# A change to a kernel

A Trainium2 kernel in raw Bass. Each change is traced through the code before it is run; then its result is given, and at the end why.

## The kernel

This version passes the check below. Parts that the changes do not touch are left out, as marked.

~~~python
import concourse.bass as bass
from concourse import mybir
from contextlib import ExitStack
P = 128
NEG_INF = 1e16
SLOPE = 0.01
# ... lines 7 to 15 stand in the diff
    B, N, K = x.shape
    HEADS, _, D = wh.shape
    T = N // P
    NM = l0_w.shape[0] // K
    CB = 8
    CHUNKS = B // CB
    PAIRS = CB // 2
    BK = CB * K
    ctx = ExitStack()
    with ctx:
        def sb(name, shape, dt=F32):
            return ctx.enter_context(nc.sbuf_tensor(name, shape, dt))
        def sem(name):
            return ctx.enter_context(nc.semaphore(name))
        bank = [ctx.enter_context(nc.psum_tensor(f"bank{i}", [P, 512], F32)) for i in range(8)]
        ident = sb("ident", [P, P])
        adj_raw = sb("adj_raw", [P, T, N])
        neg_adj = sb("neg_adj", [P, T, N])
        adj_t = sb("adj_t", [P, T, N])
        l0_raw = sb("l0_raw", [P, NM, K])
# ... lines 36 to 43 stand in the diff
        xs = sb("xs", [P, B, T, K])
        xb = sb("xb", [P, 2, CB, T, K])
        hn = sb("hn", [P, 2, T, CB, K])
        sq = sb("sq", [P, T, CB, K])
        ln_sum = sb("ln_sum", [P, CB * T])
        ln_mean = sb("ln_mean", [P, CB * T])
        ln_var = sb("ln_var", [P, CB * T])
# ... lines 51 to 61 stand in the diff
        nmax = sb("nmax", [P, 2, T])
# ... lines 63 to 70 stand in the diff
        m_u = sb("m_u", [P, T, N])
        m_msk = sb("m_msk", [P, T, N])
        m_nv = sb("m_nv", [P, T, N])
        m_nmax = sb("m_nmax", [P, T])
        m_dd = sb("m_dd", [P, T, N])
        m_pt = sb("m_pt", [P, T, N])
# ... lines 77 to 83 stand in the diff
        s_ident0 = sem("ident_zeroed")
        s_const = sem("constants_ready")
        s_w_mix = sem("conv_weights_steps")
        s_negadj = sem("neg_adj_ready")
        s_adj_tp = sem("adj_transposed")
        s_adj_t = sem("adj_t_in_sbuf")
        s_ln = sem("layernorm_step_vector")
        s_ln_m = sem("layernorm_mean")
        s_ln_sq = sem("layernorm_squares")
        s_ln_std = sem("layernorm_std")
        s_hn = sem("layernorm_ready")
        s_xb = sem("residual_with_bias")
        s_pt = sem("pairs_transposed")
        s_pt_sb = sem("pairs_in_sbuf")
# ... lines 98 to 109 stand in the diff
        h_nv = sem("head_masked_max_done")
        h_dd = sem("head_shifted_scores")
        h_st = sem("head_shifted_transposed")
# ... lines 113 to 122 stand in the diff
        m_hv_s = sem("mix_values_in_sbuf")
        m_sc = sem("mix_scores_done")
        m_us = sem("mix_scores_weighted")
        m_mk = sem("mix_mask_done")
        m_nvs = sem("mix_masked_max_done")
        m_dds = sem("mix_shifted_scores")
        m_st = sem("mix_shifted_transposed")
        m_pts = sem("mix_exp_done")
        m_av = sem("mix_applied")
        m_rss = sem("mix_reciprocal")
        m_os_first = sem("mix_output_read_out")
        m_os = sem("mix_output_steps")
        m_y = sem("mix_output_ready")
        s_out = sem("outputs_stored")
        s_apart = sem("apart")
        def slot(b, p, lag):
            q = p - lag
            g = b
            if q < 0:
                q += len(SLOTS)
                g = b - 1
            if SLOTS[q] == MIX:
                g = g - 1
            if type(g) is int and not 0 <= g < B:
                return None
            return SLOTS[q], g
        def heads(h, g):
            return g * HEADS + (h + 1)
        def mixes(g):
            return g + 2
        def rounds(eng, engine, body, mix_sems):
            for s in mix_sems:
                eng.sem_inc(s, 1)
            body(0)
            with nc.Fori(1, B, engines=[engine]) as b:
                body(b)
            body(B)
        def apart(eng):
            eng.sem_inc(s_apart, 1)
        block = ctx.enter_context(nc.Block())
        @block.sync
        def _(sp):
            xv = x.rearrange("b (p t) k -> p b (t k)", t=T)
            xd = xs[:, :, :, :].rearrange("p b t k -> p b (t k)")
            sp.dma_start(adj_raw[:, :, :], adj.rearrange("(p t) m -> p t m", t=T)).then_inc(s_ld_adj, 16)
            for c in range(CHUNKS):
                sp.dma_start(xd[:, c * CB:(c + 1) * CB, :], xv[:, c * CB:(c + 1) * CB, :]).then_inc(s_ld_x[c], 16)
            ov = out.rearrange("b (p t) k -> p b (t k)", t=T)
            def store(g):
                sp.wait_ge(m_y, g + 1)
                sp.dma_start(ov[:, bass.ds(g, 1), :], xd[:, bass.ds(g, 1), :]).then_inc(s_out, 16)
            with nc.Fori(0, B, engines=[mybir.EngineType.SP]) as g:
                store(g)
            sp.wait_ge(s_out, 16 * B)
        @block.gpsimd
        def _(pool):
            lw = l0_w.rearrange("(m k) o -> k m o", k=K)
# ... lines 180 to 198 stand in the diff
                    pool.wait_ge(s_x1, T * (c - 1))
                pool.tensor_tensor(xb[:, c % 2, :, :, :].rearrange("p b t k -> p (b t) k"),
# ... lines 201 to 209 stand in the diff
                    if h == MIX:
                        pool.wait_ge(m_nvs, mixes(g))
                        apart(pool)
                        for t in range(T):
                            last = pool.tensor_scalar(m_dd[:, t, :], m_nv[:, t, :], -1.0, m_nmax[:, t:t + 1],
                                                      ALU.mult, ALU.add)
                        last.then_inc(m_dds, 1)
                        continue
                    pool.wait_ge(h_nv, heads(h, g))
                    if not (type(g) is int and heads(h, g) <= 2):
                        pool.wait_ge(h_st, heads(h, g) - 2)
                    apart(pool)
                    for t in range(T):
# ... lines 223 to 229 stand in the diff
                act.wait_ge(s_ln, 4 * n + 2)
                act.activation(sq[:, :, :, :], hn[:, n % 2, :, :, :], ACT.Square).then_inc(s_ln_sq, 1)
                act.wait_ge(s_ln, 4 * n + 3)
                act.activation(ln_std[:, :], ln_var[:, :], ACT.Sqrt, scale=1.0 / K, bias=eps[:, :]).then_inc(s_ln_std, 1)
            def adj_copy():
                act.wait_ge(s_adj_tp, 1)
                act.activation(adj_t[:, :, :].rearrange("p t n -> p (t n)"), bank[0][:, :], ACT.Copy).then_inc(s_adj_t, 1)
            def conv_act(c):
                for i in range(2):
                    act.wait_ge(s_pt, 2 * c + i + 1)
                    if c >= 1 and i == 0:
                        act.wait_ge(s_cm, 3 * T * c)
                    act.activation(pair_t[:, 2 * i:2 * i + 2, :].rearrange("p a n -> p (a n)"), bank[i][:, :],
                                   ACT.Copy).then_inc(s_pt_sb, 1)
                for t in range(T):
                    act.wait_ge(s_cm, 3 * T * c + t + 1)
                    act.activation(conv_c[:, t, :], bank[2 + t][:, :], ACT.Copy).then_inc(s_cm_sb, 1)
                for t in range(T):
                    act.wait_ge(s_cm, 3 * T * c + T + t + 1)
                    act.activation(conv_d[:, t, :], bank[4 + t][:, :], ACT.Copy).then_inc(s_cm_sb, 1)
            act.wait_ge(s_const, 5)
            adj_copy()
            ln_act(0)
            ln_act(1)
            for c in range(CHUNKS):
# ... lines 255 to 280 stand in the diff
                            act.wait_ge(m_st, mixes(g))
                            act.activation(m_pt[:, :, :].rearrange("p t n -> p (t n)"), ST[:, :], ACT.Exp).then_inc(m_pts, 1)
                        else:
                            act.wait_ge(h_st, heads(h, g))
                            if not (type(g) is int and heads(h, g) <= 2):
                                act.wait_ge(h_av, heads(h, g) - 2)
                            act.activation(pt[:, h % 2, :, :].rearrange("p t n -> p (t n)"), ST[:, :], ACT.Exp)\
                               .then_inc(h_pt, 1)
                    if av is not None and av[0] != MIX:
# ... lines 290 to 310 stand in the diff
            for r in range(2):
                q = slice(r * K, (r + 1) * K)
# ... lines 313 to 318 stand in the diff
                                         adj_raw[:, t, :].rearrange("p (q s) -> p s q", s=T), -1.0, None, ALU.mult)
            last.then_inc(s_negadj, 1)
            def layernorm(n, c):
                src = xs[:, c * CB:(c + 1) * CB, :, :].rearrange("p b t k -> p t b k")
                dst = hn[:, n % 2, :, :, :].rearrange("p t b k -> p (t b) k")
                sqv = sq[:, :, :, :].rearrange("p t b k -> p (t b) k")
                def wide(a):
                    return a[:, :].unsqueeze(2).broadcast_to([P, CB * T, K])
                dve.tensor_reduce(ln_sum[:, :].rearrange("p (t b) -> p t b", t=T), src, AX.X, ALU.add).then_inc(s_ln, 1)
                dve.wait_ge(s_ln, 4 * n + 1)
                dve.tensor_scalar(ln_mean[:, :], ln_sum[:, :], 1.0 / K, None, ALU.mult).then_inc(s_ln_m, 1)
                dve.wait_ge(s_ln_m, n + 1)
                dve.tensor_tensor(hn[:, n % 2, :, :, :], src,
                                  wide(ln_mean).rearrange("p (t b) k -> p t b k", t=T), ALU.subtract).then_inc(s_ln, 1)
                dve.wait_ge(s_ln_sq, n + 1)
                dve.tensor_reduce(ln_var[:, :], sqv, AX.X, ALU.add).then_inc(s_ln, 1)
# ... lines 335 to 341 stand in the diff
                    dve.wait_ge(s_pt, 2 * (c - 1))
                layernorm(c, c)
            first_norm(0)
            first_norm(1)
            for c in range(CHUNKS):
                for t in range(T):
                    dve.wait_ge(s_cm, 3 * T * c + 2 * T + t + 1)
                    dve.wait_ge(s_xb, c + 1)
                    dve.tensor_tensor(xs[:, c * CB:(c + 1) * CB, t, :],
                                      bank[6 + t][:, :].rearrange("p (b k) -> p b k", b=CB),
# ... lines 352 to 362 stand in the diff
                dve.tensor_scalar(msk_, u_, 0.0, NEG_INF, ALU.is_equal, ALU.mult).then_inc(s_m, 1)
                dve.wait_ge(s_m, count)
                apart(dve)
                for t in range(T):
                    q = slice(t * N, (t + 1) * N)
                    last = dve.tensor_tensor_reduce(nv_[:, q], msk_[:, q], u_[:, q], 1.0, 3e38, ALU.add, ALU.min,
                                                    nmax_[:, t:t + 1])
# ... lines 370 to 419 stand in the diff
                            weigh(SC[:, :], *flat, m_nmax, m_us, m_mk, m_nvs, mixes(g))
                        else:
                            dve.wait_ge(h_sc, heads(h, g))
                            if not (type(g) is int and heads(h, g) <= 2):
# ... lines 424 to 429 stand in the diff
            pe.wait_ge(s_const, 5)
            pe.wait_ge(s_ld_adj, 16)
            for s in range(T):
                for t in range(T):
                    last = pe.transpose(bank[0][:, s * N + t * P:s * N + (t + 1) * P],
                                        adj_raw[:, t, s:N:T], ident[:, :])
            last.then_inc(s_adj_tp, 1)
            def conv(c):
                pe.wait_ge(s_hn, c + 1)
                for i in range(2):
# ... lines 440 to 443 left out
                    for a in range(2):
                        for t in range(T):
                            g = 2 * (2 * i + a)
                            last = pe.transpose(bank[i][:, a * N + t * P:a * N + (t + 1) * P],
                                                hn[:, c % 2, t, g:g + 2, :].rearrange("p b k -> p (b k)"), ident[:, :])
                    last.then_inc(s_pt, 1)
                for step, (source, w) in enumerate([(None, 2), (conv_c, 1), (conv_d, 0)]):
                    for t in range(T):
                        out_bank = bank[2 + 2 * step + t]
                        if step < 2 and c >= 1:
                            pe.wait_ge(s_cm_sb, 2 * T * (c - 1) + T * step + t + 1)
                        if step == 2 and c >= 1:
                            pe.wait_ge(s_x1, T * (c - 1) + t + 1)
                        if source is not None:
                            pe.wait_ge(s_cm_sb, 2 * T * c + T * step)
                            for m in range(T):
                                pe.matmul(out_bank[:, :], adj_t[:, m, t * P:(t + 1) * P], source[:, m, :],
                                          start=(m == 0), stop=False, skip_group_check=True)
                        for a in range(PAIRS):
                            if step == 0:
                                pe.wait_ge(s_pt_sb, 2 * c + a // 2 + 1)
                            if step == 0 and c == 0:
                                pe.wait_ge(s_w_mix, 3)
                            last = pe.matmul(out_bank[:, a * P:(a + 1) * P], pair_t[:, a, t * P:(t + 1) * P],
                                             conv_w[:, w, :], start=(source is None and a == 0),
                                             stop=(a == PAIRS - 1), skip_group_check=True)
# ... lines 470 to 487 stand in the diff
                    user = slot(b, p, back)
                    if user is not None and user[0] == MIX:
                        pe.wait_ge(s_mix, mixes(user[1]))
                    elif user is not None:
                        pe.wait_ge(s_head, heads(*user))
# ... lines 493 to 507 stand in the diff
                        pe.wait_ge(m_dds if mix else h_dd, mixes(g) if mix else heads(h, g))
                        free(b, p, LAG_ST, h_pt, m_pts)
                        src = m_dd if mix else dd[:, h % 2, :, :]
                        for s in range(T):
                            for t in range(T):
                                last = pe.transpose(ST[:, s * N + t * P:s * N + (t + 1) * P],
                                                    src[:, t, s * P:(s + 1) * P], ident[:, :])
                        last.then_inc(m_st if mix else h_st, 1)
# ... lines 516 to 559 stand in the diff
                                  start=(h == 0), stop=(h == HEADS - 1), skip_group_check=True).then_inc(h_wo, 1)
            rounds(pe, mybir.EngineType.PE, attend, [m_tr, m_sc, m_st, m_av])
_INS = ["x", "adj", "L0_gnn_weight", "L0_gnn_bias", "L1_gnn_Wh", "L1_gnn_bh", "L1_gnn_W_out", "L1_gnn_b_out"]
_OUTS = [((32, 256, 64), "float32")]
def kernel(**inputs):
    import numpy as _np
    import concourse.bacc as _bacc
    from concourse import mybir as _mybir
    from concourse.bass_utils import run_bass_kernel_spmd as _run
    nc = _bacc.Bacc("TRN2", target_bir_lowering=False, num_devices=1)
# ... lines 570 to 574 left out
    for i, (shape, dtype) in enumerate(_OUTS):
# ... lines 576 to 581 left out
~~~

## The check

Each version is built for the chip and then run in the instruction-level simulator with its race detector on. The run must end, and the outputs must be finite and agree with the reference within bounds. A version can fail by a data race, a semaphore race, a deadlock, NaN or inf, wrong values, a read of memory that it has not written, or a refusal by the build. The simulator fills memory that was never written with NaN and refuses most reads of bytes that still belong to an earlier tile. The race detector takes semaphore waits and drains, with what follows from them, as order. Queue order serves between TensorE's matmuls and transposes, except in the row-tile case below; on another engine it does not order a compute instruction's write after an earlier compute instruction's read, whatever the distance. It also counts as data races, when nothing orders them, two engines on one PSUM bank and 32-partition quadrant, reads included; two matmuls from different row tiles of one tiling mode into one bank and quadrant; and two Pool instructions in which different Q7 cores both read or both write the same 16 partitions, the cores being counted from each operand's start partition. A wait on an engine's compute instruction covers its earlier compute instructions. Most reads of SBUF or PSUM bytes last written under another tensor's name are refused, padding included.

## Change 1, to the kernel above

~~~diff
--- before.py
+++ after.py
@@ -7,9 +7,10 @@
 EPS = 1e-5
 MIX = "mix"
 SLOTS = [0, 1, 2, 3, 4, MIX, 5, 6, 7]
-LAG_ST, LAG_AV, LAG_CT, LAG_WO = 2, 3, 4, 5
+LAG_ST, LAG_AV, LAG_ZT, LAG_WO = 2, 3, 4, 5
 def graph_block(nc, x, adj, l0_w, l0_b, wh, bh, w_out, b_out, out):
     F32 = mybir.dt.float32
+    F32R = mybir.dt.float32r
     ALU = mybir.AluOpType
     ACT = mybir.ActivationFunctionType
     AX = mybir.AxisListType
@@ -36,8 +37,13 @@
         l0_sum = sb("l0_sum", [P, K])
         conv_w = sb("conv_w", [P, 3, P])
         l0_bias = sb("l0_bias", [P, K])
-        head_w = sb("head_w", [K, HEADS, D])
-        head_b = sb("head_b", [P, HEADS, D])
+        head_w = sb("head_w", [P, HEADS, D])
+        head_wt = sb("head_wt", [D, HEADS, 2, K])
+        head_b_rows = sb("head_b_rows", [HEADS, D])
+        head_b = sb("head_b", [D, HEADS])
+        head_hi = sb("head_hi", [P, HEADS, D], F32R)
+        head_lo = sb("head_lo", [P, HEADS, D], F32R)
+        gram = sb("gram", [P, HEADS, P], F32R)
         out_w = sb("out_w", [P, HEADS, K])
         out_b = sb("out_b", [P, K])
         eps = sb("eps", [P, 1])
@@ -51,11 +57,15 @@
         ln_std = sb("ln_std", [P, CB * T])
         ln_rs = sb("ln_rs", [P, CB * T])
         pair_t = sb("pair_t", [P, PAIRS, N])
-        conv_c = sb("conv_c", [P, T, BK])
-        conv_d = sb("conv_d", [P, T, BK])
-        x_t = sb("x_t", [K, B, N])
-        ht = sb("ht", [D, 2, N])
-        hv = sb("hv", [P, 4, T, D + 1])
+        conv_cd = sb("conv_cd", [P, 2, T, BK])
+        conv_c, conv_d = conv_cd[:, 0, :, :], conv_cd[:, 1, :, :]
+        z_two = [conv_cd[:, :, :, :].rearrange("p a t (b k) -> p (a t b k)", k=K),
+                 xb[:, :, :, :, :].rearrange("p a b t k -> p (a b t k)")]
+        z_two = [a.rearrange("p (t b r k) -> p t b r k", t=T, b=CB, r=2) for a in z_two]
+        z = sb("z", [P, B, T, K + 1])
+        zt_hi = sb("zt_hi", [P, B, N], F32R)
+        zt_lo = sb("zt_lo", [P, B, N], F32R)
+        y = sb("y", [P, 2, N], F32R)
         u = sb("u", [P, 2, T, N])
         msk = sb("msk", [P, 2, T, N])
         nv = sb("nv", [P, 2, T, N])
@@ -63,8 +73,10 @@
         dd = sb("dd", [P, 2, T, N])
         pt = sb("pt", [P, 2, T, N])
         rs = sb("rs", [P, 2, T])
-        cat = sb("cat", [P, 2, T, D])
-        catl = sb("catl", [P, 2, T, D])
+        pz = sb("pz", [P, 2, T, K])
+        pz_parts = sb("pz_parts", [P, 2, T, 2, K], F32R)
+        pzt = sb("pzt", [P, 2, N], F32R)
+        cat_raw = sb("cat_raw", [D, 2, N])
         cat_t = sb("cat_t", [D, 2, N])
         m_ht = sb("m_ht", [K, N])
         m_hv = sb("m_hv", [P, T, K + 1])
@@ -77,7 +89,7 @@
         m_rs = sb("m_rs", [P, T])
         m_o = sb("m_o", [P, T, K])
         m_l = sb("m_l", [P, T, K])
-        HT, HV, SC, ST, AV, CT, WO = bank[0], bank[1], bank[2], bank[3], bank[4], bank[5], bank[6]
+        Y, HV, SC, ST, AV, CT, WO, ZT = bank
         s_ld_x = [sem(f"x_loaded{c}") for c in range(CHUNKS)]
         s_ld_adj = sem("adj_loaded")
         s_ld_w = sem("weights_loaded")
@@ -98,12 +110,20 @@
         s_cm = sem("conv_matmuls")
         s_cm_sb = sem("conv_in_sbuf")
         s_x1 = sem("x1_ready")
+        s_two = sem("layernorm_doubled")
         s_xt = sem("graphs_transposed")
-        s_xt_sb = sem("graphs_t_in_sbuf")
-        h_ht = sem("head_proj_done")
-        h_ht_sb = sem("head_ht_in_sbuf")
-        h_tr = sem("head_values_transposed")
-        h_hv = sem("head_values_in_sbuf")
+        s_xt_hi = sem("graphs_t_high")
+        s_xt_lo = sem("graphs_t_low")
+        s_wt = sem("head_weights_transposed")
+        s_wt_sb = sem("head_weights_t_in_sbuf")
+        s_w_hi = sem("head_weights_high")
+        s_w_lo = sem("head_weights_low")
+        s_gram = sem("gram_done")
+        s_gram_hi = sem("gram_high")
+        s_gram_lo = sem("gram_low")
+        h_y = sem("head_y_done")
+        h_y_hi = sem("head_y_high")
+        h_y_lo = sem("head_y_low")
         h_sc = sem("head_scores_done")
         h_u = sem("head_scores_weighted")
         h_msk = sem("head_mask_done")
@@ -113,10 +133,14 @@
         h_pt = sem("head_exp_done")
         h_av = sem("head_applied")
         h_rs = sem("head_reciprocal")
-        h_cat = sem("head_normalised")
+        h_pz = sem("head_normalised")
+        h_pz_hi = sem("head_normalised_high")
+        h_pz_lo = sem("head_normalised_low")
+        h_zt = sem("head_normalised_transposed")
+        h_zt_sb = sem("head_normalised_t_in_sbuf")
+        h_ct = sem("head_projected")
+        h_cat = sem("head_projected_with_bias")
         h_lk = sem("head_leaky")
-        h_ct = sem("head_cat_transposed")
-        h_ct_sb = sem("head_cat_t_in_sbuf")
         h_wo = sem("head_projected_out")
         m_ht_sb = sem("mix_ht_in_sbuf")
         m_tr = sem("mix_values_transposed")
@@ -180,19 +204,20 @@
             for r in range(2):
                 pool.dma_start(l0_raw[r * K:(r + 1) * K, :, :], lw).then_inc(s_ld_w, 16)
             pool.dma_start(l0_bias[:, :], l0_b.partition_broadcast(P)).then_inc(s_ld_w, 16)
-            pool.dma_start(head_w[:, :, :], wh.rearrange("h k d -> k h d")).then_inc(s_ld_w, 16)
-            pool.dma_start(head_b[:, :, :], bh.partition_broadcast(P)).then_inc(s_ld_w, 16)
+            for r in range(2):
+                pool.dma_start(head_w[r * K:(r + 1) * K, :, :], wh.rearrange("h k d -> k h d")).then_inc(s_ld_w, 16)
+            pool.dma_start(head_b_rows[:, :], bh).then_inc(s_ld_w, 16)
             pool.dma_start(out_w[:, :, :], w_out.rearrange("(h d) o -> d h o", d=D)).then_inc(s_ld_w, 16)
             pool.dma_start(out_b[:, :], b_out.partition_broadcast(P)).then_inc(s_ld_w, 16)
             pool.memset(ident[:, :], 0.0).then_inc(s_ident0, 1)
             pool.memset(conv_w[:, :, :], 0.0).then_inc(s_const, 1)
             pool.memset(eps[:, :], EPS).then_inc(s_const, 1)
-            pool.memset(hv[:, :, :, D:D + 1], 1.0).then_inc(s_const, 1)
+            pool.memset(z[:, :, :, K:K + 1], 1.0).then_inc(s_const, 1)
             pool.memset(m_hv[:, :, K:K + 1], 1.0).then_inc(s_const, 1)
             pool.wait_ge(s_ident0, 1)
             pool.affine_select(out=ident[:, :], in_=ident[:, :], compare_op=ALU.not_equal, fill=1.0,
                                base=0, pattern=[[-1, P]], channel_multiplier=1).then_inc(s_const, 1)
-            pool.wait_ge(s_ld_w, 7 * 16)
+            pool.wait_ge(s_ld_w, 8 * 16)
             for c in range(CHUNKS):
                 pool.wait_ge(s_ld_x[c], 16)
                 if c >= 2:
@@ -201,9 +226,15 @@
                                    xs[:, c * CB:(c + 1) * CB, :, :].rearrange("p b t k -> p (b t) k"),
                                    l0_bias[:, :].unsqueeze(1).broadcast_to([P, CB * T, K]),
                                    ALU.add).then_inc(s_xb, 1)
-            def shift(b):
+            def attend(b):
                 for p in range(len(SLOTS)):
-                    now = slot(b, p, 0)
+                    now, av = (slot(b, p, k) for k in (0, LAG_AV))
+                    if av is not None and av[0] != MIX:
+                        h, g = av
+                        pool.wait_ge(h_pz_hi, heads(h, g))
+                        apart(pool)
+                        pool.tensor_tensor(pz_parts[:, h % 2, :, 1, :], pz[:, h % 2, :, :],
+                                           pz_parts[:, h % 2, :, 0, :].bitcast(F32), ALU.subtract).then_inc(h_pz_lo, 1)
                     if now is None:
                         continue
                     h, g = now
@@ -223,7 +254,7 @@
                         last = pool.tensor_scalar(dd[:, h % 2, t, :], nv[:, h % 2, t, :], -1.0,
                                                   nmax[:, h % 2, t:t + 1], ALU.mult, ALU.add)
                     last.then_inc(h_dd, 1)
-            rounds(pool, mybir.EngineType.Pool, shift, [m_dds])
+            rounds(pool, mybir.EngineType.Pool, attend, [m_dds])
         @block.scalar
         def _(act):
             def ln_act(n):
@@ -255,26 +286,52 @@
                 conv_act(c)
                 if c + 2 < CHUNKS:
                     ln_act(c + 2)
+            act.activation(head_hi[:, :, :], head_w[:, :, :], ACT.Copy).then_inc(s_w_hi, 1)
+            act.wait_ge(s_wt, 1)
+            for r in range(2):
+                act.activation(head_wt[:, :, r, :], bank[0][:, :].rearrange("d (h k) -> d h k", h=HEADS),
+                               ACT.Copy).then_inc(s_wt_sb, 1)
+            act.activation(head_b[:, :], bank[1][:, 0:HEADS], ACT.Copy).then_inc(s_wt_sb, 1)
+            for i in range(2):
+                act.wait_ge(s_gram, i + 1)
+                act.activation(gram[:, 4 * i:4 * i + 4, :].rearrange("p h k -> p (h k)"), bank[2 + i][:, :],
+                               ACT.Copy).then_inc(s_gram_hi, 1)
+            def doubled(c):
+                act.wait_ge(s_hn, CHUNKS + T * (c + 1))
+                if c >= 2:
+                    act.wait_ge(s_xt, PAIRS * (c - 1))
+                zc = z[:, c * CB:(c + 1) * CB, :, 0:K].rearrange("p b t k -> p t b k")
+                for r in range(2):
+                    act.activation(z_two[c % 2][:, :, :, r, :], zc, ACT.Copy).then_inc(s_two, 1)
             ln_act(CHUNKS)
             ln_act(CHUNKS + 1)
+            doubled(0)
+            doubled(1)
             for i in range(B // 2):
                 act.wait_ge(s_xt, i + 1)
-                act.activation(x_t[:, 2 * i:2 * i + 2, :].rearrange("k b n -> k (b n)"), bank[i % 2][0:K, :],
-                               ACT.Copy).then_inc(s_xt_sb, 1)
+                act.activation(zt_hi[:, 2 * i:2 * i + 2, :].rearrange("k b n -> k (b n)"), bank[i % 2][:, :],
+                               ACT.Copy).then_inc(s_xt_hi, 1)
                 if i % PAIRS == PAIRS - 1 and i // PAIRS + 2 < CHUNKS:
                     ln_act(CHUNKS + i // PAIRS + 2)
+                    doubled(i // PAIRS + 2)
             def attend(b):
                 for p in range(len(SLOTS)):
-                    now, st, av, ct = (slot(b, p, k) for k in (0, LAG_ST, LAG_AV, LAG_CT))
+                    now, st, av, zt = (slot(b, p, k) for k in (0, LAG_ST, LAG_AV, LAG_ZT))
                     if now is not None and now[0] == MIX:
                         act.wait_ge(h_wo, heads(HEADS - 1, now[1]))
                         act.activation(m_ht[:, :], WO[0:K, 0:N], ACT.Copy).then_inc(m_ht_sb, 1)
                     elif now is not None:
                         h, g = now
-                        act.wait_ge(h_ht, heads(h, g))
+                        act.wait_ge(h_y, heads(h, g))
                         if not (type(g) is int and heads(h, g) <= 2):
                             act.wait_ge(h_sc, heads(h, g) - 2)
-                        act.activation(ht[:, h % 2, :], HT[:, 0:N], ACT.Copy).then_inc(h_ht_sb, 1)
+                        act.activation(y[:, h % 2, :], Y[:, 0:N], ACT.Copy).then_inc(h_y_hi, 1)
+                    if zt is not None and zt[0] != MIX:
+                        h, g = zt
+                        act.wait_ge(h_zt, heads(h, g))
+                        if not (type(g) is int and heads(h, g) <= 2):
+                            act.wait_ge(h_ct, heads(h, g) - 2)
+                        act.activation(pzt[:, h % 2, :], ZT[:, 0:N], ACT.Copy).then_inc(h_zt_sb, 1)
                     if st is not None:
                         h, g = st
                         if h == MIX:
@@ -290,21 +347,26 @@
                         h, g = av
                         act.wait_ge(h_rs, heads(h, g))
                         if not (type(g) is int and heads(h, g) <= 2):
-                            act.wait_ge(h_lk, heads(h, g) - 2)
-                        for t in range(T):
-                            last = act.activation(cat[:, h % 2, t, :], AV[:, t * (D + 1):t * (D + 1) + D], ACT.Copy,
+                            act.wait_ge(h_pz_lo, heads(h, g) - 2)
+                        for t in range(T):
+                            last = act.activation(pz[:, h % 2, t, :], AV[:, t * (K + 1):t * (K + 1) + K], ACT.Copy,
                                                   scale=rs[:, h % 2, t:t + 1])
-                        last.then_inc(h_cat, 1)
-                    if ct is not None and ct[0] != MIX:
-                        h, g = ct
+                        last.then_inc(h_pz, 1)
+                        if not (type(g) is int and heads(h, g) <= 2):
+                            act.wait_ge(h_zt, heads(h, g) - 2)
+                        act.wait_ge(h_pz, heads(h, g))
+                        act.activation(pz_parts[:, h % 2, :, 0, :], pz[:, h % 2, :, :], ACT.Copy).then_inc(h_pz_hi, 1)
+                    if zt is not None and zt[0] != MIX:
+                        h, g = zt
                         act.wait_ge(h_ct, heads(h, g))
                         if not (type(g) is int and heads(h, g) <= 2):
-                            act.wait_ge(h_wo, heads(h, g) - 2)
-                        act.activation(cat_t[:, h % 2, :], CT[:, 0:N], ACT.Copy).then_inc(h_ct_sb, 1)
+                            act.wait_ge(h_lk, heads(h, g) - 2)
+                        act.activation(cat_raw[:, h % 2, :], CT[:, 0:N], ACT.Identity, bias=head_b[:, h:h + 1])\
+                           .then_inc(h_cat, 1)
             rounds(act, mybir.EngineType.Activation, attend, [m_ht_sb, m_pts])
         @block.vector
         def _(dve):
-            dve.wait_ge(s_ld_w, 7 * 16)
+            dve.wait_ge(s_ld_w, 8 * 16)
             dve.wait_ge(s_const, 5)
             dve.tensor_tensor(l0_sum[:, :], l0_raw[:, 2, :], l0_raw[:, 4, :], ALU.add).then_inc(s_w_mix, 1)
             dve.wait_ge(s_w_mix, 1)
@@ -313,6 +375,8 @@
                 dve.tensor_tensor(conv_w[q, 0, q], l0_raw[q, 0, :], l0_sum[q, :], ALU.subtract)
                 dve.tensor_tensor(conv_w[q, 1, q], l0_raw[q, 1, :], l0_raw[q, 3, :], ALU.add)
                 dve.tensor_scalar(conv_w[q, 2, q], l0_sum[q, :], 2.0, None, ALU.mult).then_inc(s_w_mix, 1)
+            dve.wait_ge(s_w_hi, 1)
+            dve.tensor_tensor(head_lo[:, :, :], head_w[:, :, :], head_hi[:, :, :].bitcast(F32), ALU.subtract).then_inc(s_w_lo, 1)
             dve.wait_ge(s_ld_adj, 16)
             for t in range(T):
                 last = dve.tensor_scalar(neg_adj[:, t, :].rearrange("p (s q) -> p s q", s=T),
@@ -335,7 +399,13 @@
                 dve.wait_ge(s_ln_std, n + 1)
                 dve.reciprocal(ln_rs[:, :], ln_std[:, :]).then_inc(s_ln, 1)
                 dve.wait_ge(s_ln, 4 * n + 4)
-                dve.scalar_tensor_tensor(dst, dst, 0.0, wide(ln_rs), ALU.max, ALU.mult).then_inc(s_hn, 1)
+                if n < CHUNKS:
+                    dve.scalar_tensor_tensor(dst, dst, 0.0, wide(ln_rs), ALU.max, ALU.mult).then_inc(s_hn, 1)
+                    return
+                for t in range(T):
+                    dve.scalar_tensor_tensor(z[:, c * CB:(c + 1) * CB, t, 0:K], hn[:, n % 2, t, :, :], 0.0,
+                                             ln_rs[:, t * CB:(t + 1) * CB].unsqueeze(2).broadcast_to([P, CB, K]),
+                                             ALU.max, ALU.mult).then_inc(s_hn, 1)
             def first_norm(c):
                 dve.wait_ge(s_ld_x[c], 16)
                 if c >= 2:
@@ -352,11 +422,22 @@
                                       xb[:, c % 2, :, t, :], ALU.add).then_inc(s_x1, 1)
                 if c + 2 < CHUNKS:
                     first_norm(c + 2)
+            for i in range(2):
+                dve.wait_ge(s_gram_hi, i + 1)
+                part = gram[K:P, 4 * i:4 * i + 4, :].rearrange("p h k -> p (h k)")
+                dve.tensor_tensor(part, bank[2 + i][K:P, :], part.bitcast(F32), ALU.subtract).then_inc(s_gram_lo, 1)
+            def low_parts(c):
+                for i in range(c * PAIRS, (c + 1) * PAIRS):
+                    dve.wait_ge(s_xt_hi, i + 1)
+                    dve.tensor_tensor(zt_lo[:, 2 * i:2 * i + 2, :].rearrange("k b n -> k (b n)"), bank[i % 2][:, :],
+                                      zt_hi[:, 2 * i:2 * i + 2, :].bitcast(F32).rearrange("k b n -> k (b n)"),
+                                      ALU.subtract).then_inc(s_xt_lo, 1)
             for c in range(CHUNKS):
                 dve.wait_ge(s_x1, T * (c + 1))
-                if c >= 2:
-                    dve.wait_ge(s_xt, PAIRS * (c - 1))
                 layernorm(CHUNKS + c, c)
+                if c >= 1:
+                    low_parts(c - 1)
+            low_parts(CHUNKS - 1)
             def weigh(scores, u_, msk_, nv_, nmax_, s_u, s_m, s_n, count):
                 dve.tensor_tensor(u_, scores, neg_adj[:, :, :].rearrange("p t n -> p (t n)"), ALU.mult).then_inc(s_u, 1)
                 dve.wait_ge(s_u, count)
@@ -370,50 +451,39 @@
                 last.then_inc(s_n, 1)
             def attend(b):
                 for p in range(len(SLOTS)):
-                    now, av = (slot(b, p, k) for k in (0, LAG_AV))
-                    if av is not None:
+                    now, av, zt = (slot(b, p, k) for k in (0, LAG_AV, LAG_ZT))
+                    if now is not None and now[0] != MIX:
+                        h, g = now
+                        dve.wait_ge(h_y_hi, heads(h, g))
+                        low = y[K:P, h % 2, :]
+                        dve.tensor_tensor(low, Y[K:P, 0:N], low.bitcast(F32), ALU.subtract).then_inc(h_y_lo, 1)
+                    if av is not None and av[0] != MIX:
                         h, g = av
-                        if h == MIX:
-                            dve.wait_ge(m_av, mixes(g))
-                            dve.reciprocal(m_rs[:, :], AV[:, K:T * (K + 1):K + 1]).then_inc(m_rss, 1)
-                            dve.wait_ge(m_rss, mixes(g))
-                            for t in range(T):
-                                last = dve.scalar_tensor_tensor(m_o[:, t, :], AV[:, t * (K + 1):t * (K + 1) + K],
-                                                                m_rs[:, t:t + 1], out_b[:, :], ALU.mult, ALU.add)
-                            last.then_inc(m_os_first, 1)
-                            dve.wait_ge(m_os_first, mixes(g))
-                            dve.scalar_tensor_tensor(m_l[:, :, :], m_o[:, :, :], SLOPE, m_o[:, :, :],
-                                                     ALU.mult, ALU.max).then_inc(m_os, 1)
-                            dve.wait_ge(m_os, mixes(g))
-                            here = xs[:, bass.ds(g, 1), :, :].rearrange("p b t k -> p (b t) k")
-                            dve.tensor_tensor(here, m_l[:, :, :], here, ALU.add).then_inc(m_y, 1)
-                        else:
-                            dve.wait_ge(h_av, heads(h, g))
-                            if not (type(g) is int and heads(h, g) <= 2):
-                                dve.wait_ge(h_cat, heads(h, g) - 2)
-                            dve.reciprocal(rs[:, h % 2, :], AV[:, D:T * (D + 1):D + 1]).then_inc(h_rs, 1)
+                        dve.wait_ge(h_av, heads(h, g))
+                        if not (type(g) is int and heads(h, g) <= 2):
+                            dve.wait_ge(h_pz, heads(h, g) - 2)
+                        dve.reciprocal(rs[:, h % 2, :], AV[:, K:T * (K + 1):K + 1]).then_inc(h_rs, 1)
+                    if av is not None and av[0] == MIX:
+                        g = av[1]
+                        dve.wait_ge(m_av, mixes(g))
+                        dve.reciprocal(m_rs[:, :], AV[:, K:T * (K + 1):K + 1]).then_inc(m_rss, 1)
+                        dve.wait_ge(m_rss, mixes(g))
+                        for t in range(T):
+                            last = dve.scalar_tensor_tensor(m_o[:, t, :], AV[:, t * (K + 1):t * (K + 1) + K],
+                                                            m_rs[:, t:t + 1], out_b[:, :], ALU.mult, ALU.add)
+                        last.then_inc(m_os_first, 1)
+                        dve.wait_ge(m_os_first, mixes(g))
+                        dve.scalar_tensor_tensor(m_l[:, :, :], m_o[:, :, :], SLOPE, m_o[:, :, :],
+                                                 ALU.mult, ALU.max).then_inc(m_os, 1)
+                        dve.wait_ge(m_os, mixes(g))
+                        here = xs[:, bass.ds(g, 1), :, :].rearrange("p b t k -> p (b t) k")
+                        dve.tensor_tensor(here, m_l[:, :, :], here, ALU.add).then_inc(m_y, 1)
                     if now is not None:
                         h, g = now
                         if h == MIX:
                             dve.wait_ge(m_tr, mixes(g))
-                            dve.tensor_copy(m_hv[:, :, 0:K], HV[:, 0:T * K].rearrange("p (t k) -> p t k", t=T)).then_inc(m_hv_s, 1)
-                        else:
-                            dve.wait_ge(h_tr, heads(h, g))
-                            if not (type(g) is int and heads(h, g) <= 4):
-                                dve.wait_ge(h_av, heads(h, g) - 4)
-                            dve.tensor_tensor(hv[:, h % 4, :, 0:D], HV[:, 0:T * D].rearrange("p (t d) -> p t d", t=T),
-                                              head_b[:, h, :].unsqueeze(1).broadcast_to([P, T, D]),
-                                              ALU.add).then_inc(h_hv, 1)
-                    if av is not None and av[0] != MIX:
-                        h, g = av
-                        dve.wait_ge(h_cat, heads(h, g))
-                        if not (type(g) is int and heads(h, g) <= 2):
-                            dve.wait_ge(h_ct, heads(h, g) - 2)
-                        dve.scalar_tensor_tensor(catl[:, h % 2, :, :], cat[:, h % 2, :, :], SLOPE, cat[:, h % 2, :, :],
-                                                 ALU.mult, ALU.max).then_inc(h_lk, 1)
-                    if now is not None:
-                        h, g = now
-                        if h == MIX:
+                            dve.tensor_copy(m_hv[:, :, 0:K], HV[:, 0:T * K].rearrange("p (t k) -> p t k", t=T))\
+                               .then_inc(m_hv_s, 1)
                             dve.wait_ge(m_sc, mixes(g))
                             dve.wait_ge(m_dds, mixes(g) - 1)
                             flat = [a[:, :, :].rearrange("p t n -> p (t n)") for a in (m_u, m_msk, m_nv)]
@@ -424,6 +494,13 @@
                                 dve.wait_ge(h_dd, heads(h, g) - 2)
                             flat = [a[:, h % 2, :, :].rearrange("p t n -> p (t n)") for a in (u, msk, nv)]
                             weigh(SC[:, :], *flat, nmax[:, h % 2, :], h_u, h_msk, h_nv, heads(h, g))
+                    if zt is not None and zt[0] != MIX:
+                        h, g = zt
+                        dve.wait_ge(h_cat, heads(h, g))
+                        if not (type(g) is int and heads(h, g) <= 2):
+                            dve.wait_ge(h_wo, heads(h, g) - 2)
+                        dve.scalar_tensor_tensor(cat_t[:, h % 2, :], cat_raw[:, h % 2, :], SLOPE, cat_raw[:, h % 2, :],
+                                                 ALU.mult, ALU.max).then_inc(h_lk, 1)
             rounds(dve, mybir.EngineType.DVE, attend, [m_hv_s, m_us, m_mk, m_nvs, m_rss, m_os_first, m_os])
         @block.tensor
         def _(pe):
@@ -470,18 +547,30 @@
                         last.then_inc(s_cm, 1)
             for c in range(CHUNKS):
                 conv(c)
+            pe.wait_ge(s_x1, T * CHUNKS)
+            for h in range(HEADS):
+                pe.transpose(bank[0][:, h * K:(h + 1) * K], head_w[0:K, h, :], ident[0:K, 0:K])
+            pe.transpose(bank[1][:, 0:HEADS], head_b_rows[:, :], ident[0:HEADS, 0:HEADS]).then_inc(s_wt, 1)
+            pe.wait_ge(s_wt_sb, 3)
+            for i in range(2):
+                for h in range(4 * i, 4 * i + 4):
+                    two = head_wt[:, h, :, :].rearrange("d r k -> d (r k)")
+                    last = pe.matmul(bank[2 + i][:, (h % 4) * P:(h % 4 + 1) * P], two, two, start=True, stop=True)
+                last.then_inc(s_gram, 1)
             for i in range(B // 2):
                 c = i // PAIRS
-                pe.wait_ge(s_hn, CHUNKS + c + 1)
+                pe.wait_ge(s_two, 2 * (c + 1))
                 if i >= 2:
-                    pe.wait_ge(s_xt_sb, i - 1)
+                    pe.wait_ge(s_xt_lo, i - 1)
                 for a in range(2):
                     for t in range(T):
                         g = 2 * (i % PAIRS) + a
-                        last = pe.transpose(bank[i % 2][0:K, a * N + t * P:a * N + (t + 1) * P],
-                                            hn[:, (CHUNKS + c) % 2, t, g, :], ident[:, :])
+                        last = pe.transpose(bank[i % 2][:, a * N + t * P:a * N + (t + 1) * P],
+                                            z_two[c % 2][:, t, g, :, :].rearrange("p r k -> p (r k)"), ident[:, :])
                 last.then_inc(s_xt, 1)
-            pe.wait_ge(s_xt_sb, B // 2)
+            pe.wait_ge(s_xt_lo, B // 2)
+            pe.wait_ge(s_gram_lo, 2)
+            pe.wait_ge(s_w_lo, 1)
             pe.wait_ge(s_negadj, 1)
             def free(b, p, lag, s_head, s_mix):
                 for back in (lag + 1, lag + 2):
@@ -493,15 +582,26 @@
                         return
             def attend(b):
                 for p in range(len(SLOTS)):
-                    now, st, av, ct, wo = (slot(b, p, k) for k in (0, LAG_ST, LAG_AV, LAG_CT, LAG_WO))
+                    now, st, av, zt, wo = (slot(b, p, k) for k in (0, LAG_ST, LAG_AV, LAG_ZT, LAG_WO))
                     if now is not None and now[0] != MIX:
                         h, g = now
                         if not (type(g) is int and heads(h, g) <= 1):
-                            pe.wait_ge(h_ht_sb, heads(h, g) - 1)
-                        apart(pe)
-                        pe.matmul(HT[:, 0:N], head_w[:, h, :],
-                                  x_t[:, bass.ds(g, 1), :].rearrange("k b n -> k (b n)"),
-                                  start=True, stop=True).then_inc(h_ht, 1)
+                            pe.wait_ge(h_y_lo, heads(h, g) - 1)
+                        for last_part, part in enumerate((zt_hi, zt_lo)):
+                            last = pe.matmul(Y[:, 0:N], gram[:, h, :],
+                                             part[:, bass.ds(g, 1), :].rearrange("k b n -> k (b n)"),
+                                             start=(last_part == 0), stop=(last_part == 1))
+                        last.then_inc(h_y, 1)
+                    if zt is not None and zt[0] != MIX:
+                        h, g = zt
+                        pe.wait_ge(h_pz_lo, heads(h, g))
+                        if not (type(g) is int and heads(h, g) <= 1):
+                            pe.wait_ge(h_zt_sb, heads(h, g) - 1)
+                        for t in range(T):
+                            last = pe.transpose(ZT[:, t * P:(t + 1) * P],
+                                                pz_parts[:, h % 2, t, :, :].bitcast(F32).rearrange("p r k -> p (r k)"),
+                                                ident[:, :])
+                        last.then_inc(h_zt, 1)
                     if st is not None:
                         h, g = st
                         mix = h == MIX
@@ -516,44 +616,53 @@
                     if av is not None:
                         h, g = av
                         mix = h == MIX
-                        w = (K if mix else D) + 1
                         pe.wait_ge(m_pts if mix else h_pt, mixes(g) if mix else heads(h, g))
-                        pe.wait_ge(m_hv_s if mix else h_hv, mixes(g) if mix else heads(h, g))
-                        free(b, p, LAG_AV, h_cat, m_os_first)
+                        if mix:
+                            pe.wait_ge(m_hv_s, mixes(g))
+                        free(b, p, LAG_AV, h_pz, m_os_first)
                         prob = m_pt if mix else pt[:, h % 2, :, :]
-                        val = m_hv if mix else hv[:, h % 4, :, :]
                         for t in range(T):
                             for s in range(T):
-                                last = pe.matmul(AV[:, t * w:(t + 1) * w], prob[:, s, t * P:(t + 1) * P],
-                                                 val[:, s, :], start=(s == 0), stop=(s == T - 1))
+                                val = m_hv[:, s, :] if mix else z[:, bass.ds(g, 1), s, :].rearrange("p b k -> p (b k)")
+                                last = pe.matmul(AV[:, t * (K + 1):(t + 1) * (K + 1)], prob[:, s, t * P:(t + 1) * P],
+                                                 val, start=(s == 0), stop=(s == T - 1))
                         last.then_inc(m_av if mix else h_av, 1)
-                    if now is not None:
+                    if zt is not None and zt[0] != MIX:
+                        h, g = zt
+                        pe.wait_ge(h_zt_sb, heads(h, g))
+                        if not (type(g) is int and heads(h, g) <= 1):
+                            pe.wait_ge(h_cat, heads(h, g) - 1)
+                        for last_part, part in enumerate((head_hi, head_lo)):
+                            last = pe.matmul(CT[:, 0:N], part[:, h, :], pzt[:, h % 2, :],
+                                             start=(last_part == 0), stop=(last_part == 1))
+                        last.then_inc(h_ct, 1)
+                    if now is not None and now[0] == MIX:
+                        g = now[1]
+                        pe.wait_ge(m_ht_sb, mixes(g))
+                        pe.wait_ge(m_hv_s, mixes(g) - 1)
+                        apart(pe)
+                        for t in range(T):
+                            last = pe.transpose(HV[:, t * K:(t + 1) * K], m_ht[:, t * P:(t + 1) * P], ident[0:K, 0:K])
+                        last.then_inc(m_tr, 1)
+                        free(b, p, 0, h_u, m_us)
+                        apart(pe)
+                        for t in range(T):
+                            last = pe.matmul(SC[:, t * N:(t + 1) * N], m_ht[:, t * P:(t + 1) * P], m_ht[:, :],
+                                             start=True, stop=True)
+                        last.then_inc(m_sc, 1)
+                    elif now is not None:
                         h, g = now
-                        mix = h == MIX
-                        w = K if mix else D
-                        src = m_ht[:, :] if mix else ht[:, h % 2, :]
-                        pe.wait_ge(m_ht_sb if mix else h_ht_sb, mixes(g) if mix else heads(h, g))
-                        free(b, p, 0, h_hv, m_hv_s)
-                        apart(pe)
-                        for t in range(T):
-                            last = pe.transpose(HV[:, t * w:(t + 1) * w], src[:, t * P:(t + 1) * P], ident[0:w, 0:w])
-                        last.then_inc(m_tr if mix else h_tr, 1)
+                        pe.wait_ge(h_y_lo, heads(h, g))
                         free(b, p, 0, h_u, m_us)
                         for t in range(T):
-                            last = pe.matmul(SC[:, t * N:(t + 1) * N], src[:, t * P:(t + 1) * P], src,
-                                             start=True, stop=True)
-                        last.then_inc(m_sc if mix else h_sc, 1)
-                    if ct is not None and ct[0] != MIX:
-                        h, g = ct
-                        pe.wait_ge(h_lk, heads(h, g))
-                        if not (type(g) is int and heads(h, g) <= 1):
-                            pe.wait_ge(h_ct_sb, heads(h, g) - 1)
-                        for t in range(T):
-                            last = pe.transpose(CT[:, t * P:(t + 1) * P], catl[:, h % 2, t, :], ident[:, :])
-                        last.then_inc(h_ct, 1)
+                            for last_part, part in enumerate((zt_hi, zt_lo)):
+                                last = pe.matmul(SC[:, t * N:(t + 1) * N], y[:, h % 2, t * P:(t + 1) * P],
+                                                 part[:, bass.ds(g, 1), :].rearrange("k b n -> k (b n)"),
+                                                 start=(last_part == 0), stop=(last_part == 1))
+                        last.then_inc(h_sc, 1)
                     if wo is not None and wo[0] != MIX:
                         h, g = wo
-                        pe.wait_ge(h_ct_sb, heads(h, g))
+                        pe.wait_ge(h_lk, heads(h, g))
                         if h == 0:
                             pe.wait_ge(m_ht_sb, mixes(g) - 1)
                         pe.matmul(WO[0:K, 0:N], out_w[:, h, :], cat_t[:, h % 2, :],
~~~

### Trace

**Step 1. Hunks in order.**
- Constants: LAG_CT becomes LAG_ZT, and F32R is added.
- Head weights: head_w grows to P partitions. head_wt, head_b_rows, head_b, head_hi, head_lo and gram are new.
- Work tensors: conv_c and conv_d become views of conv_cd. z_two views conv_cd and xb. z, zt_hi, zt_lo and y are new; x_t, ht and hv go.
- pz, pz_parts, pzt and cat_raw are new; cat and catl go.
- Banks are renamed, with ZT as bank 7.
- Semaphores: s_two, s_xt_hi/lo, s_wt, s_wt_sb, s_w_hi/lo, s_gram*, h_y*, h_pz*, h_zt* replace the old projection semaphores.
- Pool: eight weight DMAs, a ones column in z, and a residual subtraction in attend.
- ScalarE: after the conv loop come head_hi, head_wt, head_b, gram and doubled(c); attend is reworked.
- VectorE: head_lo sits after the conv_w construction. The second layernorm writes z. Low parts, gram low, y low and the cat_t leaky step follow.
- TensorE: weight transposes, Gram matmuls, two-part matmuls and new ZT/CT work.

**Step 2. Does SBUF still fit?** With N=256, K=64, B=32, T=2, HEADS=8, D=128, NM=5, the bytes per partition are:
- ident 512, three adjacency tensors 6144, l0_raw 1280, l0_sum 256, conv_w 1536, l0_bias 256: 9984.
- head_w, head_wt, head_hi, head_lo, gram at 4096 each = 20480; head_b_rows 512, head_b 32, out_w 2048, out_b 256, eps 4: running total 33316.
- xs 16384, xb 8192, hn 8192, sq 4096, five ln tensors 320, pair_t 4096, conv_cd 8192: 82788.
- z 16640, zt_hi and zt_lo 65536, y 2048: 167012.
- u, msk, nv, dd, pt 20480, nmax and rs 32: 187524.
- pz 1024, pz_parts, pzt, cat_raw, cat_t 8192: 196740.
- m_ht 1024, m_hv 520, five mix tensors 10240, m_nmax and m_rs 16, m_o and m_l 1024: 209564.

The Trainium skill's page on SBUF gives about 208 KiB usable, 212992 bytes. About 3400 bytes remain. Rounding a few small tensors up costs a couple of hundred bytes at most, so the allocation fits.

**Step 3. Are the shapes and operands legal?** z_two[0] flattens 2·2·8·64 = 2048 elements and splits them as 2·8·2·64 = 2048. The xb view has 2·8·2·64 = 2048 as well. bank[0] takes eight 64-column transposes, 512 columns. Each Gram bank takes four 128-column results, 512 columns. `part = gram[K:P, ...]` and `bank[2 + i][K:P, :]` both start at partition 64, and each VectorE subtraction has at most one PSUM input. Pool's new subtraction touches SBUF only. The printed operands show no refusal.

**Step 4. Is the weight load count right?** Pool issues two l0_raw loads, l0_bias, two head_w loads, head_b_rows, out_w and out_b: eight DMAs. `wait_ge(s_ld_w, 8 * 16)` asks for 128, exactly the full count. s_const still receives five increments: conv_w, eps, z ones, m_hv ones and ident.

**Step 5. Who meets VectorE's new wait on s_w_hi?** VectorE's queue starts with s_ld_w ≥ 128 and s_const ≥ 5, then l0_sum and the conv_w writes, bringing s_w_mix to 3. Next stands `dve.wait_ge(s_w_hi, 1)`, followed by head_lo, then neg_adj, and later `first_norm(0)`.

The only increment is on ScalarE: `act.activation(head_hi[:, :, :], head_w[:, :, :], ACT.Copy).then_inc(s_w_hi, 1)`. It is indented outside `for c in range(CHUNKS)`, after all calls of conv_act. So what ScalarE needs beforehand decides the question.

**Step 6. ScalarE from its beginning.**
- `act.wait_ge(s_const, 5)` passes once Pool has built ident.
- adj_copy waits on s_adj_tp ≥ 1. TensorE transposes adj_raw after s_const and s_ld_adj only, so this passes and s_adj_t becomes 1.
- ln_act(0) begins with `act.wait_ge(s_ln, 4 * n + 2)`, that is s_ln ≥ 2.

The increments of s_ln are in VectorE's layernorm: the tensor_reduce into ln_sum gives 1, and the subtraction into hn gives 2. layernorm(0, 0) is first called by first_norm(0), which follows the s_w_hi wait in VectorE's queue. At this point s_ln is 0.

**Step 7. Can anything break the circle?** VectorE holds at s_w_hi = 0, needing 1. ScalarE holds at s_ln = 0, needing 2. An engine's queue is in order, so head_hi cannot pass ln_act(0), ln_act(1) or the four conv_act trips; nor can first_norm pass VectorE's wait. `rounds` adds extra increments only for its listed mix semaphores: m_ht_sb and m_pts on ScalarE; m_hv_s, m_us, m_mk, m_nvs, m_rss, m_os_first and m_os on VectorE. Neither s_ln nor s_w_hi is among them. The cycle is closed.

**Step 8. The other engines at that point.** TensorE reaches conv(0) and holds at `pe.wait_ge(s_hn, c + 1)`, with s_hn = 0. Pool adds the bias for chunks 0 and 1, then at c = 2 holds at `pool.wait_ge(s_x1, T * (c - 1))`, s_x1 ≥ 2, from 0. SP finishes its loads and holds in store(0) at m_y ≥ 1. No trip of attend runs. No middle or last trip of the conv loop exists either: trip 0 is never entered on VectorE.

**Step 9. Could a race or bad read show sooner?** Before the stall, VectorE reads l0_raw after all eight loads, and ScalarE reads bank 0 after s_adj_tp. Pool reads xs after s_ld_x[c] and l0_bias after s_ld_w. xb is written for chunks 0 and 1, while its z_two alias is not used yet. Nothing printed conflicts in this prefix.

**Step 10. Later places, briefly.** head_hi would read head_w under an order carried through s_cm, s_w_mix and s_ld_w, which closes that read. doubled(0) overwrites conv_cd only after s_hn ≥ CHUNKS + 2, which follows the x1 work. The y low half is read by TensorE after `pe.wait_ge(h_y_lo, heads(h, g))`. These do not matter to the first failure, since none is reached.

**Step 11. Weighing.** The s_w_hi/s_ln cycle depends on no data or timing and is met on every schedule, before the first layernorm. The space total is near the limit yet below it, so a refusal is the lesser possibility. The forecast is a deadlock, with VectorE waiting for head_hi and ScalarE waiting for the first layernorm step.

Verdict before the run: it deadlocks (chance of passing: 2 in 100).

### Result

The version deadlocked.

~~~text
DeadlockException: Deadlock detected!
simulate(): machine quiescent with 30 timeline(s) still parked — deadlock:
  core 0 I-105: parked on SemWait { wait: SyncWait { sync_type: semaphore, id: 122, ant_name: Some("x1_ready"), wait_mode: sem_ge_imm, wait_value: Some(2), wait_reg: None }, receive_overhead_ns: 35 }
  core 0 I-1321: parked on SemWait { wait: SyncWait { sync_type: semaphore, id: 116, ant_name: Some("layernorm_ready"), wait_mode: sem_ge_imm, wait_value: Some(1), wait_reg: None }, receive_overhead_ns: 12 }
  core 0 I-2311: parked on SemWait { wait: SyncWait { sync_type: semaphore, id: 169, ant_name: Some("mix_output_ready"), wait_mode: sem_ge_reg, wait_value: None, wait_reg: Some("SP_tmp_62") }, receive_overhead_ns: 0 }
  core 0 I-289: parked on SemWait { wait: SyncWait { sync_type: semaphore, id: 112, ant_name: Some("layernorm_step_vector"), wait_mode: sem_ge_imm, wait_value: Some(2), wait_reg: None }, receive_overhead_ns: 8 }
[cut]
~~~

## Trying a fix

Steps 5 to 8 found this fault. `x1_ready` at 2 is Pool's wait, `layernorm_ready` at 1 TensorE's in `conv(0)`, `mix_output_ready` SP's; `layernorm_step_vector` at 2 is ScalarE's in `ln_act(0)`. The cut hides VectorE's `s_w_hi` wait. A repair must put that wait after the layernorm steps that ScalarE needs before `head_hi`.

~~~diff
--- before.py
+++ after.py
@@ -376,6 +376,4 @@
                 dve.tensor_tensor(conv_w[q, 1, q], l0_raw[q, 1, :], l0_raw[q, 3, :], ALU.add)
                 dve.tensor_scalar(conv_w[q, 2, q], l0_sum[q, :], 2.0, None, ALU.mult).then_inc(s_w_mix, 1)
-            dve.wait_ge(s_w_hi, 1)
-            dve.tensor_tensor(head_lo[:, :, :], head_w[:, :, :], head_hi[:, :, :].bitcast(F32), ALU.subtract).then_inc(s_w_lo, 1)
             dve.wait_ge(s_ld_adj, 16)
             for t in range(T):
@@ -423,4 +421,6 @@
                 if c + 2 < CHUNKS:
                     first_norm(c + 2)
+            dve.wait_ge(s_w_hi, 1)
+            dve.tensor_tensor(head_lo[:, :, :], head_w[:, :, :], head_hi[:, :, :].bitcast(F32), ALU.subtract).then_inc(s_w_lo, 1)
             for i in range(2):
                 dve.wait_ge(s_gram_hi, i + 1)
~~~

All first layernorms and residual sums now precede the `s_w_hi` wait, so ScalarE can finish its conv work and issue `head_hi`. TensorE still waits for `s_w_lo` before attention, and no count or allocation changes. The second layernorm, the doubled copies and the attention slots were never reached; their printed waits form no circle. A hidden race, or a refused operand in the float32r part, is the remaining risk, so a pass is likely but not sure. Chance of passing: 77 in 100.

The patched version passed the check.

The pass confirms that the moved wait breaks the circle and that no hidden race or refusal follows in this check; the patched version was not run on a chip. The patch cures the fault. `head_lo` stays where TensorE still waits for it through `s_w_lo`. It gives up only the place before the `neg_adj` work, where `head_lo` could not run while `head_hi` stood behind ScalarE's conv work. The sentence that a repair must put that wait later is too strict: `head_hi` reads only `head_w`, so by the printed code it could instead be issued ahead of `ln_act(0)`, after a wait on `s_ld_w` for 8 * 16 (not run).

## Why change 1 failed

The rule: an in-order queue must not wait for an increment that the other engine issues only after work queued behind that wait. It comes from the code's waits; the Trainium skill's page on debugging hangs names unsatisfiable semaphore waits as a cause. Before the change, VectorE waited ahead of `first_norm(0)` only for loads, Pool's constants and its own step, none of which needs ScalarE. A chip would hang too (not run).

The trace in hindsight. The forecast of the deadlock was right. Steps 5 to 7 decided it. Step 8's values for TensorE (1) and Pool (2) match the printed waits; for SP the message confirms the semaphore only, since its value is held in a register. One statement in step 1 is false: `head_b` is not new, since the earlier version had it as [P, HEADS, D] and the change reshapes it to [D, HEADS]. This does not touch the forecast. The sum of step 2 recounts to 209564 bytes, below about 208 KiB, but NM = 5 there is inferred from the highest printed index of `l0_raw`, as the input shapes are left out. The result settles the doubt about space: the simulator ran, so the build did not refuse. Step 10's later accesses were not reached in the failing run; the patched version reached them and passed.

To carry over. When an instruction is added early in one engine's queue with a wait on another engine, list what that other engine must pass before its increment, and check that none of those waits needs work queued behind the new wait.
